# A change to a kernel

A Trainium2 kernel in raw Bass. Each change is traced through the code before it is run; then its result is given, and at the end why.

## The inputs

From the reference program:

~~~python
kernel_name = 'mk_seq_postln_d1_jaxref_r4_2a5f77'
_drawn_inputs = setup_inputs
def setup_inputs(seed: int=0):
    np.random.seed(seed)
    _w = jnp.asarray
    def _L0_attn_setup():
        import jax, jax.numpy as jnp
        import numpy as np
        D_MODEL = 256
        N_HEADS = 16
        KV_HEADS = 4
        D_HEAD = D_MODEL // N_HEADS
        EPS = 1.1920929e-07
        def _rope_factor(n, d_head):
            i = jnp.arange(d_head)
            theta = jnp.power(10000.0, -2.0 * (i // 2).astype(jnp.float32) / d_head)
            pos = jnp.arange(n, dtype=jnp.float32)
            ang = pos[:, None] * theta[None, :]
            cos = jnp.cos(ang)
            sin = jnp.sin(ang) * jnp.where(jnp.arange(n) % 2 == 0, -1.0, 1.0)[:, None]
            return cos + sin
        key = jax.random.key(seed)
        ks = jax.random.split(key, 6)
        b, n = (2, 512)
        s = 1.0 / np.sqrt(D_MODEL)
        return {'x': jax.random.normal(ks[0], (b, n, D_MODEL), dtype=jnp.float32), 'w_q': jax.random.normal(ks[1], (D_MODEL, D_MODEL), dtype=jnp.float32) * s, 'w_k': jax.random.normal(ks[2], (D_MODEL, KV_HEADS * D_HEAD), dtype=jnp.float32) * s, 'w_v': jax.random.normal(ks[3], (D_MODEL, KV_HEADS * D_HEAD), dtype=jnp.float32) * s, 'w_o': jax.random.normal(ks[4], (D_MODEL, D_MODEL), dtype=jnp.float32) * s, 'norm_w': jnp.ones((D_MODEL,), dtype=jnp.float32)}
    _L0_attn_in = _L0_attn_setup()
    def _L0_ffn_setup():
        import jax, jax.numpy as jnp
        import numpy as np
        EPS = 1e-05
        key = jax.random.key(seed)
        kx, kw, kb = jax.random.split(key, 3)
        B, S, K, N = (8, 2048, 256, 256)
        x = jax.random.normal(kx, (B, S, K), dtype=jnp.float32)
        W = jax.random.normal(kw, (N, K), dtype=jnp.float32) * 0.02
        weight_scale = jnp.maximum(jnp.max(jnp.abs(W), axis=1, keepdims=True) / 127.0, EPS)
        weight_int8 = jnp.clip(jnp.round(W / weight_scale), -128, 127).astype(jnp.int8)
        bias = jax.random.normal(kb, (N,), dtype=jnp.float32) * 0.01
        return {'x': x, 'weight_int8': weight_int8, 'weight_scale': weight_scale, 'bias': bias}
    _L0_ffn_in = _L0_ffn_setup()
    _d = {'L0_attn_x': _L0_attn_in['x'], 'L0_attn_w_q': _L0_attn_in['w_q'], 'L0_attn_w_k': _L0_attn_in['w_k'], 'L0_attn_w_v': _L0_attn_in['w_v'], 'L0_attn_w_o': _L0_attn_in['w_o'], 'L0_attn_norm_w': _L0_attn_in['norm_w'], 'L0_ffn_weight_int8': _L0_ffn_in['weight_int8'], 'L0_ffn_weight_scale': _L0_ffn_in['weight_scale'], 'L0_ffn_bias': _L0_ffn_in['bias']}
    _x0 = _d['L0_attn_x']
    _d['L0_attn_x'] = jax.random.normal(jax.random.fold_in(jax.random.key(seed), 1), (8, 1024, 256), dtype=_x0.dtype)
    del _x0
    return _d
def setup_inputs(seed=0):
    import zlib
    import numpy as np
    out = dict(_drawn_inputs(seed))
    spreads = {'L0_attn_norm_w': (1.0, 0.6)}
    factors = {'L0_ffn_bias': 5.845}
    for name, (base, spread) in spreads.items():
        noise = np.random.default_rng([zlib.crc32(name.encode()), seed]).standard_normal(out[name].shape)
        drawn = base * np.exp(spread * noise) if base else spread * noise
        out[name] = jnp.asarray(drawn.astype(out[name].dtype))
    for name, factor in factors.items():
        out[name] = (out[name] * factor).astype(out[name].dtype)
    return out
~~~

## The kernel

This version passes the check below. Parts that the changes do not touch are left out, as marked.

~~~python
P = 128
NB, SEQ, DM = 8, 1024, 256
NH, NKV, DH = 16, 4, 16
TILES = SEQ // P
HALVES = DM // P
UNITS = NH // NKV
CHUNK = 512
NPART = 6
KROWS = NPART * DH
SROWS = KROWS + 3
VW = 32
NEG = -3.0e38
RMS_EPS, LN_EPS, Q_EPS = 1.1920929e-07, 1e-05, 1e-05
MAGIC = 12582912.0
STEPS_OF_UNIT = [(c, kt) for c in range(SEQ // CHUNK) for kt in range(4 * (c + 1))]
UNIT_STEPS = len(STEPS_OF_UNIT)
STEPS = UNITS * UNIT_STEPS
def step_of(n):
    u, s = divmod(n, UNIT_STEPS)
    c, kt = STEPS_OF_UNIT[s]
    q0 = max(0, kt * P - c * CHUNK)
    return u, c, kt, q0, kt >= 4 * c
DIAGS_OF_UNIT = [i for i, (c, kt) in enumerate(STEPS_OF_UNIT) if kt >= 4 * c]
DIAGS = UNITS * len(DIAGS_OF_UNIT)
def diags_before(n):
    u, s = divmod(n, UNIT_STEPS)
    return u * len(DIAGS_OF_UNIT) + sum(d < s for d in DIAGS_OF_UNIT)
# ... lines 28 to 38 left out
MAX_BANKS = max_banks()
NMB = len(MAX_BANKS)
RING = 3
assert UNIT_STEPS * NKV % RING == 0
JRING = 4
SLOTS = NKV
PV_SLOT = 1
OUT_HEAD, JOB_HEAD, SIDE_HEAD = 2, 0, 2
LEADS = [14, 12, 12, 14]
FIRST_LEAD = 10
STEP_ROOM = 384
PE_ROOM = {"xT": 60, "kv": 180, "q": 180, "vT": 60, "out": 60, "sT": 60, "wo": 180}
DVE_ROOM = {"kv": 160, "q": 160, "out": 160, "wo": 400}
MAX_STEP = 8
OUT_STEPS = 2, 6
ST_STEPS = 3, 5, 9, 11
WO_STEPS = 4, 7, 10, 12
XT_STEPS = 13, 15, 16, 17
KV_STEPS = 19, 21
Q_STEPS = 22, 23, 25, 27
VT_STEP = 24
JOBS = {}
def put(step, kind, i, of=0):
    assert step not in JOBS
    JOBS[step] = (kind, i, of)
# ... lines 64 to 80 left out
RESULT_LAG = 6
SUMSQ_STEP = 3
RMS_STEP = 7
SCALE_STEPS = [8, 9, 14, 16]
PART_STEPS = [22, 23, 24, 25, 27, 30]
FIRST_JOBS = [("xT", 0), ("xT", 1), ("xT", 2), ("xT", 3), ("kv", 0), ("kv", 1), ("q", 0), ("q", 1), ("vT", 0),
              ("q", 2), ("q", 3)]
LAST_STEPS = 43, 44, 45, 46
LAST_JOBS = ("sT", 0), ("wo", 0), ("sT", 1), ("wo", 1)
W_LOADS = 6 * HALVES + 1
BUILT, INITS = 3, 2
LN_STEP = 13
NORM_STEP = 18
AMAX_STEP = 21
LAST_MAX = max(JOBS)
assert JOBS[LAST_MAX][0] == "max" and LAST_MAX + 2 < STEPS
NJOB = {"xT": 4, "kv": 2, "q": 4, "vT": 1, "max": UNITS, "out": 2 * UNITS, "sT": 4, "wo": 4}
def banks_at(n, first=False):
    def room(i):
        return CHUNK - step_of(i)[3] + STEP_ROOM + PE_ROOM.get(kind_at(i), 0) - DVE_ROOM.get(kind_at(i - 1), 0)
    def kind_at(i):
        return JOBS[i][0] if i in JOBS else ""
# ... lines 103 to 144 left out
ENTRIES = job_ring()
PLACE = {entry: at for at, entry in enumerate(ENTRIES)}
def attention_ffn(nc, x, w_q, w_k, w_v, w_o, norm_w, w8, wscale, bias, rope, out):
# ... lines 148 to 150 left out
    ALU, ACT, AX = mybir.AluOpType, mybir.ActivationFunctionType, mybir.AxisListType
    F32, BF16, I32 = mybir.dt.float32, mybir.dt.bfloat16, mybir.dt.int32
    with ExitStack() as ctx:
        def sb(name, shape, dt=F32):
            return ctx.enter_context(nc.sbuf_tensor(name, shape, dt))
        def sem(name):
            return ctx.enter_context(nc.semaphore(name))
        rows = sb("rows", [P, NB, TILES, DM])
        w_q_sb = sb("w_q_sb", [P, HALVES, DM])
        w_kv_sb = sb("w_kv_sb", [P, HALVES, P])
        w_o_sb = sb("w_o_sb", [P, HALVES, DM])
        norm_sb = sb("norm_sb", [P, HALVES])
        rope_sb = sb("rope_sb", [P, SEQ])
# ... lines 164 to 175 left out
        inv_rms = sb("inv_rms", [P, TILES])
        junk = sb("junk", [P, 2, DM], BF16)
        xn = sb("xn", [P, 2, 2, DM])
# ... lines 179 to 181 left out
        parts = sb("parts", [P, 2, 3, SEQ], BF16)
        qst = [sb(f"qst{h}", [SROWS, 8, SEQ], BF16) for h in range(HALVES)]
        kst = [sb(f"kst{p}", [SROWS, NKV, SEQ], BF16) for p in range(2)]
# ... lines 185 to 192 left out
        w8_sb = prob[:, 0].bitcast(I32).rearrange("p (h n) w -> p h (n w)", h=HALVES)
# ... lines 194 to 217 left out
        ps_t = ctx.enter_context(nc.psum_tensor("ps_t", [P, RING, CHUNK], F32))
        ps_m = ctx.enter_context(nc.psum_tensor("ps_m", [P, JRING, CHUNK], F32))
        ps_o = ctx.enter_context(nc.psum_tensor("ps_o", [P, CHUNK], F32))
        banks_a = [ps_t[:, 0], ps_t[:, 1], ps_t[:, 2], ps_o[:, :]]
        banks_b = [ps_m[:, g] for g in range(JRING)]
        def ring_bank(kind, b, i):
            return ps_m[:, PLACE[kind, b, i] % JRING]
        def first_bank(n):
            return (banks_a[:3] + banks_b)[n % 7]
        scratch = nc.dram_tensor("scratch", [3, P, 3, SEQ], BF16).ap()
        w_in = sem("w_in")
        x0_in = sem("x0_in")
        x1_in = sem("x1_in")
        x_in = sem("x_in")
        built = sem("built")
        scaled = sem("scaled")
        inited = sem("inited")
        w8T_full = sem("w8T_full")
        w8T_done = sem("w8T_done")
        sumsq_done = sem("sumsq_done")
        rms_done = sem("rms_done")
        xn_done = sem("xn_done")
        full = {k: sem(f"full_{k}") for k in NJOB}
        free = {k: sem(f"free_{k}") for k in NJOB}
        free_v = sem("free_v")
        part1 = sem("part1")
        part2 = sem("part2")
        rest_done = sem("rest_done")
        part3 = sem("part3")
        parts_out = sem("parts_out")
        k_in = sem("k_in")
        q_in = [sem(f"q{u}_in") for u in range(UNITS)]
        first_out = sem("first_out")
        bank_full = sem("bank_full")
        bank_read = sem("bank_read")
        max_done = sem("max_done")
        max_chain = sem("max_chain")
        max_in = sem("max_in")
        scores = sem("scores")
        exped = sem("exped")
# ... lines 258 to 288 left out
        block = ctx.enter_context(nc.Block())
        def every_batch(eng, body):
            for b in range(NB):
                body(b, b % 2, (b - 1) // 2 if b % 2 else b // 2, b == 0, b == NB - 1)
        def wait_apart(eng, semaphore, value):
            if not isinstance(value, int):
                value = eng.to_reg(value)
                eng.wait_ge(w_in, 16)
            eng.wait_ge(semaphore, value)
        def wait_read(eng, kind, i, b):
            eng.wait_ge(free[kind], b * NJOB[kind] + i + 1)
            if kind == "kv":
                eng.wait_ge(free_v, b * NJOB[kind] + i + 1)
        def wait_full(eng, kind, i, b):
            eng.wait_ge(full[kind], b * NJOB[kind] + i + 1)
        @block.sync
        def _(sp):
            sp.dma_start(rows[:, 0], x[0].rearrange("(t p) d -> p t d", p=P)).then_inc(x0_in, 16)
            for h in range(HALVES):
                half = slice(h * P, (h + 1) * P)
                sp.dma_start(w_q_sb[:, h], w_q[half]).then_inc(w_in, 16)
                sp.dma_start(w_kv_sb[:, h, 0:64], w_k[half]).then_inc(w_in, 16)
                sp.dma_start(w_kv_sb[:, h, 64:128], w_v[half]).then_inc(w_in, 16)
                sp.dma_start(w_o_sb[:, h], w_o[half]).then_inc(w_in, 16)
                sp.dma_start(w8_sb[:, h, 0:2 * DM], w8[half].bitcast(I32)).then_inc(w_in, 16)
                sp.dma_start(norm_sb[:, h:h + 1], norm_w[half].rearrange("(p o) -> p o", o=1)).then_inc(w_in, 16)
            sp.dma_start(rope_sb[:, :], rope).then_inc(w_in, 16)
            sp.dma_start(wscale_sb[:, :], wscale.rearrange("n o -> o n").to_broadcast([P, DM])).then_inc(const_in, 16)
            sp.dma_start(bias_sb[:, :], bias.rearrange("(o n) -> o n", o=1).to_broadcast([P, DM])).then_inc(const_in, 16)
            def load_x(batches, landed):
                for b in batches:
                    sp.dma_start(rows[:, b], x[b].rearrange("(t p) d -> p t d", p=P)).then_inc(landed, 16)
            def store_parts(sec, b):
                if b:
                    for landed in ((k_in,), q_in[0:2], q_in[2:4])[sec]:
                        sp.wait_ge(landed, b * 96)
                sp.wait_ge(part3, b * 6 + 2 * sec + 2)
                n = (NKV, 8, 8)[sec] * DH
                sp.dma_start(scratch[sec, 0:n], parts[0:n, sec % 2]).then_inc(parts_out, 16)
            def load_stack(stack, sec, heads, order, b, landed):
                sp.wait_ge(parts_out, b * 48 + 16 * sec + 16)
                for t, part in enumerate(order):
                    src = scratch[sec, heads.start * DH:heads.stop * DH, part].rearrange("(h d) n -> d h n", d=DH)
                    sp.dma_start(stack[t * DH:(t + 1) * DH, heads], src).then_inc(landed, 16)
            Q_ORDER, K_ORDER = (0, 0, 0, 1, 1, 2), (0, 1, 2, 0, 1, 0)
            def load_k(b, par):
                load_stack(kst[par], 0, slice(0, NKV), K_ORDER, b, k_in)
            def load_q(half, b):
                for j, heads in enumerate((slice(0, NKV), slice(NKV, 8))):
                    load_stack(qst[half], 1 + half, heads, Q_ORDER, b, q_in[2 * half + j])
            def load_max(u, b):
                wait_read(sp, "max", u, b)
                h0 = NKV * (u % 2)
                for s in range(3):
                    n = NKV * TILES
                    dst = qst[u // 2][KROWS + s:KROWS + s + 1, h0:h0 + NKV].rearrange("o h (t q) -> o (h t) q", q=P)
                    sp.dma_start(dst, max_rows[n * s:n * (s + 1), :]).then_inc(max_in, 16)
            store_parts(0, 0)
            load_k(0, 0)
            sp.wait_ge(part3, 4)
            for heads, out_ in ((slice(0, NKV), first_out), (slice(NKV, 8), parts_out)):
                at = slice(heads.start * DH, heads.stop * DH)
                sp.dma_start(scratch[1, at], parts[at, 1]).then_inc(out_, 16)
            for heads, out_, value, in_ in ((slice(0, NKV), first_out, 16, q_in[0]), (slice(NKV, 8), parts_out, 32, q_in[1])):
                sp.wait_ge(out_, value)
                for t, part in enumerate(Q_ORDER):
                    src = scratch[1, heads.start * DH:heads.stop * DH, part].rearrange("(h d) n -> d h n", d=DH)
                    sp.dma_start(qst[0][t * DH:(t + 1) * DH, heads], src).then_inc(in_, 16)
            store_parts(2, 0)
            load_x([1], x1_in)
            load_max(0, 0)
            def batch(b, par, prior, first, last):
                if not first:
                    wait_apart(sp, pv_done, b * STEPS)
                load_q(1, b)
                load_max(1, b)
                if first:
                    load_x(range(2, NB // 2), x_in)
                load_max(2, b)
                if first:
                    load_x(range(NB // 2, NB), x_in)
                if not last:
                    store_parts(0, b + 1)
                    load_k(b + 1, 1 - par)
                    store_parts(1, b + 1)
                    wait_apart(sp, pv_done, b * STEPS + 2 * UNIT_STEPS)
                    load_q(0, b + 1)
                load_max(3, b)
                if not last:
                    store_parts(2, b + 1)
                    load_max(0, b + 1)
            every_batch(sp, batch)
            def store_half(g, half):
                sp.wait_ge(o_done, g * 8 + 4 * half + (2 if g == NB - 1 and half else 4))
                if g == NB - 1 and half:
                    sp.wait_ge(o_last, 2)
                tiles = slice(4 * half, 4 * half + 4)
                sp.dma_start(out[g].rearrange("(t p) d -> p t d", p=P)[:, tiles], z[g % 4][:, tiles]).then_inc(z_free[g % 4], 16)
            for g in range(NB):
                store_half(g, 0)
                store_half(g, 1)
            for r in range(4):
                sp.wait_ge(z_free[r], NB // 4 * 32)
        @block.tensor
        def _(pe):
# ... lines 394 to 401 left out
            def job(kind, i, b, par, before, bank_, tail=False):
                if kind == "vT":
                    wait_apart(pe, free["kv"], b * 2 + 2)
                    pe.wait_ge(free_v, b * 2 + 2)
                if before:
                    wait_read(pe, *before)
                if kind == "xT":
                    pe.wait_ge(xn_done, b * 4 + i + 1)
                    for h in range(HALVES):
                        for t in range(2):
                            last = pe.transpose(bank_[:, (2 * h + t) * P:(2 * h + t + 1) * P],
                                                xn[:, i % 2, t, h * P:(h + 1) * P], ident[:, :])
                elif kind == "kv":
                    wait_read(pe, "xT", 3, b)
                    for h in range(HALVES):
                        last = pe.matmul(bank_, w_kv_sb[:, h], xnT[:, h, i * CHUNK:(i + 1) * CHUNK],
                                         start=h == 0, stop=h == HALVES - 1)
                elif kind == "q":
                    half, c = divmod(i, 2)
                    for h in range(HALVES):
                        last = pe.matmul(bank_, w_q_sb[:, h, half * P:(half + 1) * P],
                                         xnT[:, h, c * CHUNK:(c + 1) * CHUNK], start=h == 0, stop=h == HALVES - 1)
                elif kind == "vT":
                    for t in range(TILES):
                        last = pe.transpose(bank_[:, t * 64:(t + 1) * 64], qkv[64:128, 0, t * P:(t + 1) * P],
                                            ident[64:128, 64:128])
                elif kind == "max":
                    pe.wait_ge(max_chain, (b * UNITS + i) * 4 + 4)
                    last = pe.transpose(bank_.bitcast(BF16)[0:3 * NKV * TILES, 0:P],
                                        max_parts[:, :, :].rearrange("p s n -> p (s n)"), ident_bf[:, :])
                elif kind == "out":
                    pe.wait_ge(o_read, b * 8 + i + 1)
                    for t in range(4):
                        last = pe.transpose(bank_[:, t * P:(t + 1) * P], o_sb[:, t * P:(t + 1) * P], ident[:, :])
                elif kind == "sT":
                    wait_read(pe, "out", 6 if isinstance(b, int) and b == NB - 1 and i < 2 else 7, b)
                    for h in range(HALVES):
                        for t in range(2):
                            last = pe.transpose(bank_[:, (2 * h + t) * P:(2 * h + t + 1) * P],
                                                s_sb[:, 2 * i + t, h * P:(h + 1) * P], ident[:, :])
                elif kind == "wo":
                    wait_read(pe, "sT", i, b)
                    for t in range(2):
                        for h in range(HALVES):
                            last = pe.matmul(bank_[:, t * DM:(t + 1) * DM], (xnT[:, h, i * 2 * P:] if tail else sT[:, h])[:, t * P:(t + 1) * P],
                                             w_o_sb[:, h], start=h == 0, stop=h == HALVES - 1)
                last.then_inc(full[kind], 1)
            def bank(b, par, i):
                u, k = divmod(i, NMB)
                qt, heads, k0, length, _ = MAX_BANKS[k]
                if i % NMB == 0:
                    if u == 0:
                        pe.wait_ge(k_in, b * 96 + 96)
                    pe.wait_ge(q_in[u], b * 96 + 96)
                ring = ring_bank("bank", b, i)
                wait_place("bank", b, i)
                for n, j in enumerate(heads):
                    last = pe.matmul(ring[:, n * length:(n + 1) * length],
                                     qst[u // 2][0:KROWS, NKV * (u % 2) + j, qt * P:(qt + 1) * P],
                                     kst[par][0:KROWS, j, k0:k0 + length], start=True, stop=True)
                last.then_inc(bank_full, 1)
# ... lines 463 to 483 left out
                        wait_read(pe, "vT", 0, b)
                for j in range(NKV):
                    last = pe.matmul(ps_o[VW * j:VW * (j + 1), q0:CHUNK], vst[par][:, kt, j], prob[:, n % 3, j, q0:CHUNK],
                                     start=kt == 0, stop=kt == 4 * c + 3)
                last.then_inc(pv_done, 1)
            pe.wait_ge(built, 2)
            pe.wait_ge(scaled, 4)
            for n, (kind, i) in enumerate(FIRST_JOBS):
                job(kind, i, 0, 0, (*FIRST_JOBS[n - 7], 0) if n >= 7 else None, first_bank(n))
            pe.wait_ge(built, BUILT)
            for h in range(HALVES):
                for g in range(HALVES):
                    last = pe.transpose(ps_o[:, :].bitcast(BF16)[:, (2 * h + g) * P:(2 * h + g + 1) * P],
                                        w8_bf[:, g, h * P:(h + 1) * P], ident_bf[:, :])
            last.then_inc(w8T_full, 1)
            before = ("q", 3, 0)
            wait_read(pe, *before)
            pe.wait_ge(inited, INITS)
            for i in range(NMB + FIRST_LEAD):
                bank(0, 0, i)
                if i == NMB + 3:
                    wait_place("max", 0, 0)
                    job("max", 0, 0, 0, None, ring_bank("max", 0, 0))
            for head in range(NKV):
                scores_t(0, 0, 0, head)
            def batch(b, par, prior, first, last):
                jobs = jobs_of(b, first, last)
                for n in range(STEPS):
                    for slot in range(SLOTS):
                        if n + 1 < STEPS:
                            scores_t(b, par, n + 1, slot)
                        elif not last:
                            scores_t(b + 1, 1 - par, 0, slot)
                        if slot == PV_SLOT:
                            if n:
                                times_v(b, par, n - 1)
                            elif not first:
                                times_v(b - 1, 1 - par, STEPS - 1)
                        for i in banks_at(n, first)[slot]:
                            if i < UNITS * NMB:
                                bank(b, par, i)
                            elif not last:
                                bank(b + 1, 1 - par, i - UNITS * NMB)
                    if n in jobs:
                        kind, i, of, other = jobs[n]
                        wait_place(kind, of, i)
                        job(kind, i, of, par ^ other, None, ring_bank(kind, of, i))
# ... lines 531 to 567 left out
        @block.scalar
        def _(act):
            def sumsq_pair(i, b, second):
                if second:
                    pass
                elif isinstance(b, int) and b == 0:
                    act.wait_ge(x0_in, 16)
                else:
                    if isinstance(b, int) and b == 1:
                        act.wait_ge(x1_in, 16)
                    else:
                        act.wait_ge(x_in, 16 * (NB - 2))
                    if i == 0:
                        act.wait_ge(rms_done, b)
                t = 2 * i + second
                if t >= 2 or not (isinstance(b, int) and b == 0):
                    act.wait_ge(sumsq_done, b * 8 + t - 1)
                act.activation(junk[:, t % 2], rows[:, b, t], ACT.Square, accum_out=sumsq[:, t:t + 1]).then_inc(sumsq_done, 1)
            def job(kind, i, b, par, bank_, tail=False):
                if kind not in ("xT", "kv", "vT", "max", "sT"):
                    return
                wait_full(act, kind, i, b)
                later = not (isinstance(b, int) and b == 0)
                if kind == "xT":
                    if later and i == 0:
                        wait_full(act, "q", 3, b - 1)
                    act.activation(xnT[:, :, 2 * i * P:2 * (i + 1) * P], bank_.rearrange("p (h n) -> p h n", h=HALVES),
                                   ACT.Copy).then_inc(free["xT"], 1)
                elif kind == "kv":
                    if later and i == 0:
                        act.wait_ge(rest_done, b * 6)
                        wait_full(act, "vT", 0, b - 1)
                    act.activation(qkv[64:128, 0, i * CHUNK:(i + 1) * CHUNK], bank_[64:128], ACT.Copy).then_inc(free_v, 1)
                elif kind == "vT":
                    act.activation(vst[par][:, :, :, 0:DH], bank_.rearrange("p (t j d) -> p t j d", t=TILES, d=DH),
                                   ACT.Copy).then_inc(free["vT"], 1)
                elif kind == "max":
                    if not (isinstance(b, int) and b == 0 and i == 0):
                        act.wait_ge(max_in, (b * UNITS + i) * 48)
                    act.activation(max_rows[:, :], bank_.bitcast(BF16)[0:3 * NKV * TILES, 0:P], ACT.Copy).then_inc(free["max"], 1)
                elif kind == "sT":
                    if not tail and not (isinstance(b, int) and b == 0 and i == 0):
                        act.wait_ge(full["wo"], b * 4 + i)
                    act.activation(xnT[:, :, i * 2 * P:(i + 1) * 2 * P] if tail else sT[:, :, :], bank_.rearrange("p (h n) -> p h n", h=HALVES),
                                   ACT.Copy).then_inc(free["sT"], 1)
            def first_part(h, b):
                sec, c = divmod(h, 2)
                if sec == 0:
                    act.wait_ge(free["kv"], b * 2 + c + 1)
                    act.wait_ge(free_v, b * 2 + c + 1)
                else:
                    act.wait_ge(free["q"], b * 4 + h - 1)
                if c == 0 and (sec == 2 or not (isinstance(b, int) and b == 0)):
                    act.wait_ge(parts_out, b * 48 + (0, -16, 16)[sec])
                cols = slice(c * CHUNK, (c + 1) * CHUNK)
                act.activation(parts[:, sec % 2, 0, cols], qkv[:, sec % 2, cols], ACT.Copy).then_inc(part1, 1)
            def second_part(h, b):
                sec, c = divmod(h, 2)
                act.wait_ge(rest_done, b * 6 + h + 1)
                cols = slice(c * CHUNK, (c + 1) * CHUNK)
                act.activation(parts[:, sec % 2, 1, cols], rest[:, cols], ACT.Copy).then_inc(part2, 1)
            def exp(b, n, head):
                u, c, kt, q0, _ = step_of(n)
# ... lines 631 to 634 left out
                act.activation(prob[:, n % 3, head, q0:CHUNK], ps_t[:, i % RING, q0:CHUNK], ACT.Exp,
                               scale=DH ** -0.5).then_inc(exped, 1)
            def read_output(b, i):
                u, c = divmod(i, 2)
                act.wait_ge(pv_done, b * STEPS + u * UNIT_STEPS + (4, UNIT_STEPS)[c])
                if not (isinstance(b, int) and b == 0 and i == 0):
                    act.wait_ge(full["out"], b * 8 + i)
                act.activation(o_sb[:, :], ps_o[:, :], ACT.Copy).then_inc(o_read, 1)
            def normalise(b, t, half=0):
                if t % 4 == 0:
                    act.wait_ge(ln_chain, b * 3 + 3 * half + 3)
                act.activation(rows[:, b, t], resid[:, t], ACT.Identity, scale=rstd[:, t:t + 1],
                               bias=shift[:, t:t + 1]).then_inc(y_done, 1)
            for i in range(4):
                sumsq_pair(i, 0, False)
                sumsq_pair(i, 0, True)
            def split_section(sec):
                for part in (first_part, second_part):
                    for h in (2 * sec, 2 * sec + 1):
                        part(h, 0)
            for n, (kind, i) in enumerate(FIRST_JOBS):
                job(kind, i, 0, 0, first_bank(n))
                if (kind, i) == ("kv", 1):
                    split_section(0)
                if (kind, i) == ("q", 1):
                    split_section(1)
            split_section(2)
            act.wait_ge(w8T_full, 1)
            act.activation(w8T[:, :, :], ps_o[:, :].bitcast(BF16)[:, 0:4 * P].rearrange("p (h n) -> p h n", h=HALVES),
                           ACT.Copy).then_inc(w8T_done, 1)
            job("max", 0, 0, 0, ring_bank("max", 0, 0))
            def batch(b, par, prior, first, last):
                jobs = jobs_of(b, first, last)
                for n in range(STEPS):
                    u, s = divmod(n, UNIT_STEPS)
                    for head in range(NKV):
                        exp(b, n, head)
                        if head == OUT_HEAD:
                            if s == 5:
                                read_output(b, 2 * u)
                            if s == 1 and u:
                                read_output(b, 2 * u - 1)
                            if n == 1 and not first:
                                read_output(b - 1, 7)
                        if head == JOB_HEAD and n - 2 in jobs:
                            kind, i, of, other = jobs[n - 2]
                            job(kind, i, of, par ^ other, ring_bank(kind, of, i))
                        if not last and head in (SIDE_HEAD, 3) and 0 <= n - SUMSQ_STEP < 4:
                            sumsq_pair(n - SUMSQ_STEP, b + 1, head == 3)
                        if not last and head == SIDE_HEAD and n - 1 in PART_STEPS:
                            second_part(PART_STEPS.index(n - 1), b + 1)
                        if not last and head == 3 and n in PART_STEPS:
                            first_part(PART_STEPS.index(n), b + 1)
                        if not first and head in (SIDE_HEAD, 3) and 0 <= n - NORM_STEP < 4:
                            normalise(b - 1, 2 * (n - NORM_STEP) + (head == 3))
# ... lines 690 to 736 left out
        def _(dve):
            def job(kind, i, b, par, bank_):
                if kind not in ("kv", "q", "out", "wo"):
                    return
                wait_full(dve, kind, i, b)
                if kind == "kv":
                    if i == 0 and not (isinstance(b, int) and b == 0):
                        dve.wait_ge(rest_done, b * 6)
                    cols = slice(i * CHUNK, (i + 1) * CHUNK)
                    dve.tensor_tensor(qkv[0:64, 0, cols], bank_[0:64], rope_sb[0:64, cols], ALU.mult).then_inc(free["kv"], 1)
                elif kind == "q":
                    half, c = divmod(i, 2)
                    cols = slice(c * CHUNK, (c + 1) * CHUNK)
                    if i == 2:
                        dve.wait_ge(rest_done, b * 6 + 2)
                        wait_full(dve, "vT", 0, b)
                    dve.tensor_tensor(qkv[:, 1 - half, cols], bank_, rope_sb[:, cols], ALU.mult).then_inc(free["q"], 1)
                elif kind == "out":
                    u, c = divmod(i, 2)
                    o = bank_.rearrange("p (t j w) -> p t j w", t=4, w=VW)
                    if b or i:
                        dve.wait_ge(free["out"], b * 8 + i)
                    dve.reciprocal(denom_inv[:, :, :], o[:, :, :, DH]).then_inc(denom, 1)
                    dve.wait_ge(denom, b * 8 + i + 1)
                    dst = s_sb[:, 4 * c:4 * c + 4, 4 * DH * u:4 * DH * (u + 1)].rearrange("p t (j d) -> p t j d", d=DH)
                    dve.tensor_tensor(dst, o[:, :, :, 0:DH], denom_inv[:, :, :].unsqueeze(3).broadcast_to([P, 4, NKV, DH]),
                                      ALU.mult).then_inc(free["out"], 1)
                elif kind == "wo":
                    if i == 0 and not (isinstance(b, int) and b == 0):
                        dve.wait_ge(y_done, b * 8)
                    dve.scalar_tensor_tensor(out=resid[:, 2 * i:2 * i + 2], in0=rows[:, b, 2 * i:2 * i + 2], scalar=2.0,
                                             in1=bank_.rearrange("p (t n) -> p t n", t=2), op0=ALU.mult,
                                             op1=ALU.add).then_inc(free["wo"], 1)
                    wait_read(dve, "wo", i, b)
                    for t in (2 * i, 2 * i + 1):
                        last = dve.bn_stats(stats[:, t], resid[:, t])
                    last.then_inc(stats_done, 1)
                    if i == 0 and not (isinstance(b, int) and b == 0):
                        wait_apart(dve, ln_chain, b * 3)
                    wait_apart(dve, stats_done, b * 4 + i + 1)
                    for t in (2 * i, 2 * i + 1):
                        last = dve.bn_aggr(mean_var[:, t], stats[:, t])
                    last.then_inc(mv_done, 1)
            def bank(b, i):
                u, k = divmod(i, NMB)
                qt, heads, k0, length, diag = MAX_BANKS[k]
                wait_apart(dve, bank_full, b * UNITS * NMB + i + 1)
                if k == 0 and not (isinstance(b, int) and b == 0 and i == 0):
                    wait_apart(dve, max_done, b * UNITS + u)
                n = len(heads)
                view = ring_bank("bank", b, i)[:, 0:n * length].rearrange("p (j k) -> p j k", j=n)
                table = maxes[:, :, :].rearrange("p (j t) s -> p j t s", j=NKV)[:, heads[0]:heads[0] + n, qt]
                if diag:
                    if i >= 2 or b:
                        dve.wait_ge(bank_read, b * UNITS * NMB + i - 1)
                    for m in range(n):
                        last = dve.tensor_tensor_reduce(masked[:, i % 2, m * length:(m + 1) * length], view[:, m, :],
                                                        causal[:, CHUNK - length:CHUNK], 1.0, NEG, ALU.add, ALU.max,
                                                        table[:, m, 1:2])
                else:
                    last = dve.tensor_reduce(table[:, :, 0:1], view, AX.X, ALU.max)
                last.then_inc(bank_read, 1)
                if k == NMB - 1:
                    dve.wait_ge(bank_read, b * UNITS * NMB + i + 1)
                    if not (isinstance(b, int) and b == 0 and u == 0):
                        dve.wait_ge(max_chain, (b * UNITS + u) * 4)
                    dve.tensor_reduce(minus_max[:, :], maxes[:, :, :], AX.X, ALU.max, negate=True).then_inc(max_done, 1)
# ... lines 804 to 815 left out
            def remainder(h, b):
# ... lines 817 to 819 left out
                if h >= 2 or not (isinstance(b, int) and b == 0):
                    dve.wait_ge(part3, b * 6 + h - 1)
                dve.tensor_tensor(rest[:, cols], qkv[:, sec % 2, cols], parts[:, sec % 2, 0, cols], ALU.subtract).then_inc(rest_done, 1)
            def third_part(h, b):
                sec, c = divmod(h, 2)
                cols = slice(c * CHUNK, (c + 1) * CHUNK)
                dve.wait_ge(part2, b * 6 + h + 1)
                dve.tensor_tensor(parts[:, sec % 2, 2, cols], rest[:, cols], parts[:, sec % 2, 1, cols], ALU.subtract).then_inc(part3, 1)
            dve.wait_ge(w_in, W_LOADS * 16)
            for h in range(HALVES):
                for w in (w_q_sb, w_kv_sb):
                    dve.tensor_scalar(w[:, h], w[:, h], norm_sb[:, h:h + 1], None, ALU.mult).then_inc(scaled, 1)
            for p in range(2):
                dve.memset(vst[p][:, :, :, DH:VW], 0.0)
                dve.memset(kst[p][KROWS:SROWS, :, :], 1.0)
            dve.memset(maxes[:, :, :], NEG)
            dve.memset(magic_sb[:, :], MAGIC)
            dve.memset(minus_magic[:, :], -MAGIC)
            dve.memset(amax[:, :], 0.0).then_inc(inited, 1)
            dve.wait_ge(inited, 1)
            for p in range(2):
                last = dve.memset(vst[p][:, :, :, DH:DH + 1], 1.0)
            last.then_inc(inited, 1)
            for n, (kind, i) in enumerate(FIRST_JOBS):
                job(kind, i, 0, 0, first_bank(n))
                if (kind, i) in (("kv", 1), ("q", 1), ("q", 3)):
                    h = 2 * (("kv", 1), ("q", 1), ("q", 3)).index((kind, i))
                    remainder(h, 0)
                    remainder(h + 1, 0)
                    third_part(h, 0)
# ... lines 850 to 852 left out
            def batch(b, par, prior, first, last):
                jobs = jobs_of(b, first, last)
                for n in range(STEPS):
                    if n - 1 in jobs:
                        kind, i, of, other = jobs[n - 1]
                        job(kind, i, of, par ^ other, ring_bank(kind, of, i))
                    for slot in range(SLOTS):
                        for i in banks_at(n, first)[slot]:
                            if i < UNITS * NMB:
                                bank(b, i)
                            elif not last:
                                bank(b + 1, i - UNITS * NMB)
                    if not first and 0 <= n - AMAX_STEP < 4:
                        row_amax(n - AMAX_STEP, b - 1)
# ... lines 867 to 926 left out
        def _(pool):
# ... lines 928 to 937 left out
            def rms(b):
                wait_apart(pool, sumsq_done, b * 8 + 8)
                pool.tensor_scalar(meansq[:, :], sumsq[:, :], 1.0 / DM, RMS_EPS, ALU.mult, ALU.add).then_inc(rms_chain, 1)
                pool.wait_ge(rms_chain, b + 1)
                pool.tensor_tensor(inv_rms[:, :], meansq[:, :], minus_half[:, :], ALU.pow).then_inc(rms_done, 1)
            def scale_rows(i, b):
                if i == 0:
                    pool.wait_ge(rms_done, b + 1)
                if i >= 2 or not (isinstance(b, int) and b == 0):
                    pool.wait_ge(full["xT"], b * 4 + i - 1)
                t = slice(2 * i, 2 * i + 2)
                pool.tensor_tensor(xn[:, i % 2], rows[:, b, t], inv_rms[:, t].unsqueeze(2).broadcast_to([P, 2, DM]),
                                   ALU.mult).then_inc(xn_done, 1)
# ... lines 951 to 962 left out
            def split_max(b, u):
                n = b * UNITS + u
                if not (isinstance(b, int) and b == 0 and u == 0):
                    wait_apart(pool, full["max"], n)
                wait_apart(pool, max_done, n + 1)
                pool.tensor_copy(max_parts[:, 0], minus_max[:, :]).then_inc(max_chain, 1)
                pool.wait_ge(max_chain, n * 4 + 1)
                pool.tensor_tensor(max_rest[:, :], minus_max[:, :], max_parts[:, 0], ALU.subtract).then_inc(max_chain, 1)
                wait_apart(pool, max_chain, n * 4 + 2)
                pool.tensor_copy(max_parts[:, 1], max_rest[:, :]).then_inc(max_chain, 1)
                pool.wait_ge(max_chain, n * 4 + 3)
                pool.tensor_tensor(max_parts[:, 2], max_rest[:, :], max_parts[:, 1], ALU.subtract).then_inc(max_chain, 1)
            def layer_norm(mv, out_rstd, out_shift, chain, done, value, ready, n, parts_done, tiles=slice(0, TILES)):
                wait_apart(pool, done, value)
                pool.tensor_scalar(var_eps[:, tiles], mv[:, tiles, 1], LN_EPS, None, ALU.add).then_inc(chain, 1)
                pool.wait_ge(chain, n * 3 + 1)
                for sem_, value in ready:
                    pool.wait_ge(sem_, value)
                pool.tensor_tensor(out_rstd[:, tiles], var_eps[:, tiles], minus_half[:, tiles], ALU.pow).then_inc(chain, 1)
                pool.wait_ge(chain, n * 3 + 2)
                pool.tensor_tensor(minus_mean[:, tiles], mv[:, tiles, 0], out_rstd[:, tiles], ALU.mult).then_inc(ln_part, 1)
                wait_apart(pool, ln_part, parts_done)
                pool.tensor_scalar(out_shift[:, tiles], minus_mean[:, tiles], -1.0, 0.0, ALU.mult, ALU.add).then_inc(chain, 1)
            def first_norm(b):
                layer_norm(mean_var, rstd, shift, ln_chain, mv_done, b * 4 + 4,
                           () if isinstance(b, int) and b == 0 else ((y_done, b * 8),), b, b + 1)
            def mask(b, n):
                u, c, kt, q0, _ = step_of(n)
                wait_apart(pool, exped, (b * STEPS + n + 1) * NKV)
                block_ = prob[:, n % 3, :, q0:q0 + P]
                pool.affine_select(out=block_, in_=block_, compare_op=ALU.is_ge, fill=0.0, base=0,
                                   pattern=[[0, NKV], [1, P]], channel_multiplier=-1).then_inc(maskd, 1)
            rms(0)
            for i in range(4):
                scale_rows(i, 0)
            pool.wait_ge(w_in, W_LOADS * 16)
            pool.tensor_copy(w8_bf[:, :, :], w8_sb[:, :, 0:2 * DM].rearrange("p h (n w) -> p h n w", w=2)[:, :, :, 0]).then_inc(built, 1)
            split_max(0, 0)
            def batch(b, par, prior, first, last):
                for n in range(STEPS):
                    u, s = divmod(n, UNIT_STEPS)
                    if step_of(n)[4]:
                        mask(b, n)
                    if s == MAX_STEP:
                        if u < UNITS - 1:
                            split_max(b, u + 1)
                        elif not last:
                            split_max(b + 1, 0)
                    if not last:
                        if n == RMS_STEP:
                            rms(b + 1)
                        if n in SCALE_STEPS:
                            scale_rows(SCALE_STEPS.index(n), b + 1)
                        if n in PART_STEPS:
                            remainder(PART_STEPS.index(n), b + 1)
                        if n - 1 in PART_STEPS:
                            third_part(PART_STEPS.index(n - 1), b + 1)
                    if not first and n == LN_STEP + 1:
                        first_norm(b - 1)
            every_batch(pool, batch)
            b = NB - 1
            def add_bias(g, i):
                pool.tensor_tensor(y_bias[:, i].rearrange("p (t n) -> p t n", t=2), rows[:, g, 2 * i:2 * i + 2],
                                   bias_sb[:, :].unsqueeze(1).broadcast_to([P, 2, DM]), ALU.add).then_inc(biased, 1)
            for half in range(2):
                layer_norm(mean_var, rstd, shift, ln_chain, mv_done, b * 4 + 2 * half + 2, ((y_done, b * 8),), b + half,
# ... lines 1029 to 1045 left out
            def second_norm(g):
                layer_norm(z_mean_var[g % 2], z_rstd[g % 2], z_shift[g % 2], fln_chain, z_mv, g * 4 + 4,
                           ((o_done, (g - 1) * 8),) if g >= 2 else (), g, NB + g + 2)
            every_batch(pool, ffn)
_INS = ["L0_attn_x", "L0_attn_w_q", "L0_attn_w_k", "L0_attn_w_v", "L0_attn_w_o", "L0_attn_norm_w",
        "L0_ffn_weight_int8", "L0_ffn_weight_scale", "L0_ffn_bias"]
def rope_table():
# ... lines 1053 to 1056 left out
    return np.ascontiguousarray(np.tile((np.cos(ang) + np.sin(ang) * sign).T, (P // DH, 1)).astype(np.float32))
def kernel(**inputs):
# ... lines 1059 to 1066 left out
        if a.dtype.kind in "iu":
            laid_out[name] = a.astype(_np.int64)
    laid_out["rope"] = rope_table()
    for name, a in laid_out.items():
        arrays[f"in_{name}_dram"] = a
        args.append(nc.dram_tensor(f"in_{name}_dram", a.shape, _mybir.dt.from_np(a.dtype), kind="ExternalInput").ap())
    args.append(nc.dram_tensor("out_0_dram", (NB, SEQ, DM), _mybir.dt.float32, kind="ExternalOutput").ap())
# ... lines 1074 to 1077 left out
~~~

## The check

Each version is built for the chip and then run in the instruction-level simulator with its race detector on. The run must end, and the outputs must be finite and agree with the reference within bounds. A version can fail by a data race, a semaphore race, a deadlock, NaN or inf, wrong values, a read of memory that it has not written, or a refusal by the build. The simulator fills memory that was never written with NaN and refuses most reads of bytes that still belong to an earlier tile.

## Change 1, to the kernel above

~~~diff
--- before.py
+++ after.py
@@ -87,7 +87,7 @@
               ("q", 2), ("q", 3)]
 LAST_STEPS = 43, 44, 45, 46
 LAST_JOBS = ("sT", 0), ("wo", 0), ("sT", 1), ("wo", 1)
-W_LOADS = 6 * HALVES + 1
+W_LOADS = 4 * HALVES
 BUILT, INITS = 3, 2
 LN_STEP = 13
 NORM_STEP = 18
@@ -226,7 +226,10 @@
             return (banks_a[:3] + banks_b)[n % 7]
         scratch = nc.dram_tensor("scratch", [3, P, 3, SEQ], BF16).ap()
         w_in = sem("w_in")
-        x0_in = sem("x0_in")
+        x0_in = [sem(f"x0_in{p}") for p in range(2)]
+        rope_in = sem("rope_in")
+        wo_in = sem("wo_in")
+        w8_in = sem("w8_in")
         x1_in = sem("x1_in")
         x_in = sem("x_in")
         built = sem("built")
@@ -237,6 +240,7 @@
         sumsq_done = sem("sumsq_done")
         rms_done = sem("rms_done")
         xn_done = sem("xn_done")
+        xn_odd = sem("xn_odd")
         full = {k: sem(f"full_{k}") for k in NJOB}
         free = {k: sem(f"free_{k}") for k in NJOB}
         free_v = sem("free_v")
@@ -248,6 +252,7 @@
         k_in = sem("k_in")
         q_in = [sem(f"q{u}_in") for u in range(UNITS)]
         first_out = sem("first_out")
+        first_k_out = sem("first_k_out")
         bank_full = sem("bank_full")
         bank_read = sem("bank_read")
         max_done = sem("max_done")
@@ -295,6 +300,11 @@
                 value = eng.to_reg(value)
                 eng.wait_ge(w_in, 16)
             eng.wait_ge(semaphore, value)
+        def wait_stored(eng, count):
+            if count == 1:
+                eng.wait_ge(first_k_out, 16)
+            else:
+                eng.wait_ge(parts_out, 16 * count - 16)
         def wait_read(eng, kind, i, b):
             eng.wait_ge(free[kind], b * NJOB[kind] + i + 1)
             if kind == "kv":
@@ -303,16 +313,14 @@
             eng.wait_ge(full[kind], b * NJOB[kind] + i + 1)
         @block.sync
         def _(sp):
-            sp.dma_start(rows[:, 0], x[0].rearrange("(t p) d -> p t d", p=P)).then_inc(x0_in, 16)
+            for p in range(2):
+                t = slice(4 * p, 4 * p + 4)
+                sp.dma_start(rows[:, 0, t], x[0].rearrange("(t p) d -> p t d", p=P)[:, t]).then_inc(x0_in[p], 16)
+            sp.dma_start(rope_sb[:, :], rope).then_inc(rope_in, 16)
             for h in range(HALVES):
                 half = slice(h * P, (h + 1) * P)
-                sp.dma_start(w_q_sb[:, h], w_q[half]).then_inc(w_in, 16)
-                sp.dma_start(w_kv_sb[:, h, 0:64], w_k[half]).then_inc(w_in, 16)
-                sp.dma_start(w_kv_sb[:, h, 64:128], w_v[half]).then_inc(w_in, 16)
-                sp.dma_start(w_o_sb[:, h], w_o[half]).then_inc(w_in, 16)
-                sp.dma_start(w8_sb[:, h, 0:2 * DM], w8[half].bitcast(I32)).then_inc(w_in, 16)
-                sp.dma_start(norm_sb[:, h:h + 1], norm_w[half].rearrange("(p o) -> p o", o=1)).then_inc(w_in, 16)
-            sp.dma_start(rope_sb[:, :], rope).then_inc(w_in, 16)
+                sp.dma_start(w8_sb[:, h, 0:2 * DM], w8[half].bitcast(I32)).then_inc(w8_in, 16)
+                sp.dma_start(w_o_sb[:, h], w_o[half]).then_inc(wo_in, 16)
             sp.dma_start(wscale_sb[:, :], wscale.rearrange("n o -> o n").to_broadcast([P, DM])).then_inc(const_in, 16)
             sp.dma_start(bias_sb[:, :], bias.rearrange("(o n) -> o n", o=1).to_broadcast([P, DM])).then_inc(const_in, 16)
             def load_x(batches, landed):
@@ -324,9 +332,9 @@
                         sp.wait_ge(landed, b * 96)
                 sp.wait_ge(part3, b * 6 + 2 * sec + 2)
                 n = (NKV, 8, 8)[sec] * DH
-                sp.dma_start(scratch[sec, 0:n], parts[0:n, sec % 2]).then_inc(parts_out, 16)
+                sp.dma_start(scratch[sec, 0:n], parts[0:n, sec % 2]).then_inc(parts_out if b or sec else first_k_out, 16)
             def load_stack(stack, sec, heads, order, b, landed):
-                sp.wait_ge(parts_out, b * 48 + 16 * sec + 16)
+                wait_stored(sp, b * 3 + sec + 1)
                 for t, part in enumerate(order):
                     src = scratch[sec, heads.start * DH:heads.stop * DH, part].rearrange("(h d) n -> d h n", d=DH)
                     sp.dma_start(stack[t * DH:(t + 1) * DH, heads], src).then_inc(landed, 16)
@@ -344,12 +352,11 @@
                     dst = qst[u // 2][KROWS + s:KROWS + s + 1, h0:h0 + NKV].rearrange("o h (t q) -> o (h t) q", q=P)
                     sp.dma_start(dst, max_rows[n * s:n * (s + 1), :]).then_inc(max_in, 16)
             store_parts(0, 0)
-            load_k(0, 0)
             sp.wait_ge(part3, 4)
             for heads, out_ in ((slice(0, NKV), first_out), (slice(NKV, 8), parts_out)):
                 at = slice(heads.start * DH, heads.stop * DH)
                 sp.dma_start(scratch[1, at], parts[at, 1]).then_inc(out_, 16)
-            for heads, out_, value, in_ in ((slice(0, NKV), first_out, 16, q_in[0]), (slice(NKV, 8), parts_out, 32, q_in[1])):
+            for heads, out_, value, in_ in ((slice(0, NKV), first_out, 16, q_in[0]), (slice(NKV, 8), parts_out, 16, q_in[1])):
                 sp.wait_ge(out_, value)
                 for t, part in enumerate(Q_ORDER):
                     src = scratch[1, heads.start * DH:heads.stop * DH, part].rearrange("(h d) n -> d h n", d=DH)
@@ -406,7 +413,10 @@
                 if before:
                     wait_read(pe, *before)
                 if kind == "xT":
-                    pe.wait_ge(xn_done, b * 4 + i + 1)
+                    if b:
+                        pe.wait_ge(xn_done, b * 4 + i - 1)
+                    else:
+                        pe.wait_ge((xn_done, xn_odd)[i % 2], i // 2 + 1)
                     for h in range(HALVES):
                         for t in range(2):
                             last = pe.transpose(bank_[:, (2 * h + t) * P:(2 * h + t + 1) * P],
@@ -487,8 +497,9 @@
                                      start=kt == 0, stop=kt == 4 * c + 3)
                 last.then_inc(pv_done, 1)
             pe.wait_ge(built, 2)
-            pe.wait_ge(scaled, 4)
             for n, (kind, i) in enumerate(FIRST_JOBS):
+                if (kind, i) == ("kv", 0):
+                    pe.wait_ge(scaled, 4)
                 job(kind, i, 0, 0, (*FIRST_JOBS[n - 7], 0) if n >= 7 else None, first_bank(n))
             pe.wait_ge(built, BUILT)
             for h in range(HALVES):
@@ -499,6 +510,7 @@
             before = ("q", 3, 0)
             wait_read(pe, *before)
             pe.wait_ge(inited, INITS)
+            pe.wait_ge(wo_in, 32)
             for i in range(NMB + FIRST_LEAD):
                 bank(0, 0, i)
                 if i == NMB + 3:
@@ -571,7 +583,7 @@
                 if second:
                     pass
                 elif isinstance(b, int) and b == 0:
-                    act.wait_ge(x0_in, 16)
+                    act.wait_ge(x0_in[i // 2], 16)
                 else:
                     if isinstance(b, int) and b == 1:
                         act.wait_ge(x1_in, 16)
@@ -618,7 +630,7 @@
                 else:
                     act.wait_ge(free["q"], b * 4 + h - 1)
                 if c == 0 and (sec == 2 or not (isinstance(b, int) and b == 0)):
-                    act.wait_ge(parts_out, b * 48 + (0, -16, 16)[sec])
+                    wait_stored(act, b * 3 + (0, -1, 1)[sec])
                 cols = slice(c * CHUNK, (c + 1) * CHUNK)
                 act.activation(parts[:, sec % 2, 0, cols], qkv[:, sec % 2, cols], ACT.Copy).then_inc(part1, 1)
             def second_part(h, b):
@@ -645,6 +657,12 @@
                     act.wait_ge(ln_chain, b * 3 + 3 * half + 3)
                 act.activation(rows[:, b, t], resid[:, t], ACT.Identity, scale=rstd[:, t:t + 1],
                                bias=shift[:, t:t + 1]).then_inc(y_done, 1)
+            for h in range(HALVES):
+                half = slice(h * P, (h + 1) * P)
+                act.dma_start(w_q_sb[:, h], w_q[half]).then_inc(w_in, 16)
+                act.dma_start(w_kv_sb[:, h, 0:64], w_k[half]).then_inc(w_in, 16)
+                act.dma_start(w_kv_sb[:, h, 64:128], w_v[half]).then_inc(w_in, 16)
+                act.dma_start(norm_sb[:, h:h + 1], norm_w[half].rearrange("(p o) -> p o", o=1)).then_inc(w_in, 16)
             for i in range(4):
                 sumsq_pair(i, 0, False)
                 sumsq_pair(i, 0, True)
@@ -658,6 +676,10 @@
                     split_section(0)
                 if (kind, i) == ("q", 1):
                     split_section(1)
+            act.wait_ge(first_k_out, 16)
+            for t, part in enumerate((0, 1, 2, 0, 1, 0)):
+                keys = scratch[0, 0:NKV * DH, part].rearrange("(h d) n -> d h n", d=DH)
+                act.dma_start(kst[0][t * DH:(t + 1) * DH, 0:NKV], keys).then_inc(k_in, 16)
             split_section(2)
             act.wait_ge(w8T_full, 1)
             act.activation(w8T[:, :, :], ps_o[:, :].bitcast(BF16)[:, 0:4 * P].rearrange("p (h n) -> p h n", h=HALVES),
@@ -825,10 +847,6 @@
                 cols = slice(c * CHUNK, (c + 1) * CHUNK)
                 dve.wait_ge(part2, b * 6 + h + 1)
                 dve.tensor_tensor(parts[:, sec % 2, 2, cols], rest[:, cols], parts[:, sec % 2, 1, cols], ALU.subtract).then_inc(part3, 1)
-            dve.wait_ge(w_in, W_LOADS * 16)
-            for h in range(HALVES):
-                for w in (w_q_sb, w_kv_sb):
-                    dve.tensor_scalar(w[:, h], w[:, h], norm_sb[:, h:h + 1], None, ALU.mult).then_inc(scaled, 1)
             for p in range(2):
                 dve.memset(vst[p][:, :, :, DH:VW], 0.0)
                 dve.memset(kst[p][KROWS:SROWS, :, :], 1.0)
@@ -840,6 +858,18 @@
             for p in range(2):
                 last = dve.memset(vst[p][:, :, :, DH:DH + 1], 1.0)
             last.then_inc(inited, 1)
+            dve.wait_ge(w_in, W_LOADS * 16)
+            for h in range(HALVES):
+                for w in (w_q_sb, w_kv_sb):
+                    dve.tensor_scalar(w[:, h], w[:, h], norm_sb[:, h:h + 1], None, ALU.mult).then_inc(scaled, 1)
+            for i in (1, 3):
+                dve.wait_ge(rms_done, 1)
+                if i == 3:
+                    dve.wait_ge(full["xT"], 2)
+                t = slice(2 * i, 2 * i + 2)
+                dve.tensor_tensor(xn[:, 1], rows[:, 0, t], inv_rms[:, t].unsqueeze(2).broadcast_to([P, 2, DM]),
+                                  ALU.mult).then_inc(xn_odd, 1)
+            dve.wait_ge(rope_in, 16)
             for n, (kind, i) in enumerate(FIRST_JOBS):
                 job(kind, i, 0, 0, first_bank(n))
                 if (kind, i) in (("kv", 1), ("q", 1), ("q", 3)):
@@ -993,9 +1023,9 @@
                 pool.affine_select(out=block_, in_=block_, compare_op=ALU.is_ge, fill=0.0, base=0,
                                    pattern=[[0, NKV], [1, P]], channel_multiplier=-1).then_inc(maskd, 1)
             rms(0)
-            for i in range(4):
-                scale_rows(i, 0)
-            pool.wait_ge(w_in, W_LOADS * 16)
+            scale_rows(0, 0)
+            scale_rows(2, 0)
+            pool.wait_ge(w8_in, 32)
             pool.tensor_copy(w8_bf[:, :, :], w8_sb[:, :, 0:2 * DM].rearrange("p h (n w) -> p h n w", w=2)[:, :, :, 0]).then_inc(built, 1)
             split_max(0, 0)
             def batch(b, par, prior, first, last):
~~~

### Trace

1. Hunks in order.
- `W_LOADS` goes from 13 to 8.
- `x0_in` becomes two semaphores. `rope_in`, `wo_in`, `w8_in`, `xn_odd` and `first_k_out` are new.
- `wait_stored` is new.
- SP loads `rows[:, 0]` in two halves, then rope, w8 and w_o on their own semaphores.
- `store_parts(0, 0)` increments `first_k_out`. `load_stack` uses `wait_stored`. `load_k(0, 0)` goes, and the q_in[1] load waits `parts_out` 16.
- PE: the `xT` waits change, `scaled` moves to before `kv` 0, and a `wo_in` wait is added.
- ACT: `x0_in[i // 2]`, `wait_stored` in `first_part`, eight weight DMAs, and six key DMAs into `kst[0]`.
- DVE: weight scaling moves after the memsets, two `xn[:, 1]` products and a `rope_in` wait are added.
- Pool: `scale_rows` 0 and 2 only for batch 0, and a `w8_in` wait.

2. `w_in`: does 128 mean every weight? ACT issues, for each of two halves, w_q, w_k, w_v and norm_w, four DMAs of 16: 2 x 4 x 16 = 128 = `W_LOADS * 16`. DVE waits for the full total, the only safe value by the Trainium skill's DMA page, where intermediate counts say nothing. The `wait_apart` use of `w_in` at 16 runs only for a non-int value, and `every_batch` passes Python ints. Closed.

3. Loads that left `w_in`. Rope is read by DVE in `kv` and `q`; `dve.wait_ge(rope_in, 16)` stands before the job loop, with one DMA. w8 has two DMAs and `pool.wait_ge(w8_in, 32)`. w_o has two DMAs and `pe.wait_ge(wo_in, 32)` before any `bank`, hence before `wo`. `w_q_sb` and `w_kv_sb` reach PE through `scaled` 4, waited just before `kv` 0, the first job that reads either; `xT` reads only `xn` and `ident`. `w8_sb` overlays `prob[:, 0]`: does an exp overwrite it before Pool's copy? PE waits `built` 3 before the w8 transposes and hence before the first scores, which exp needs. Closed.

4. Can `built` reach 2 through the w8 copy instead of the identities? The other increments are in left-out lines. The copy follows `scale_rows(2, 0)`, which waits `full["xT"]` 1, and PE gives that only after `built` 2. So the copy is the third increment.

5. x halves. `sumsq_pair` i=0,1 covers tiles 0..3 and waits `x0_in[0]`; i=2,3 covers tiles 4..7 and waits `x0_in[1]`. The SP slices are 0:4 and 4:8. Pool's `rms(0)` waits `sumsq_done` 8, so `rms_done` 1 implies both halves landed. DVE waits `rms_done` 1 before reading `rows[:, 0, t]` and `inv_rms`. Every byte has a writer that is waited for.

6. `xn` in batch 0. Pool writes slot 0 for i=0 (`xn_done` 1); for i=2 it waits `full["xT"]` 1 and gives `xn_done` 2. DVE writes slot 1 for i=1 (`xn_odd` 1); for i=3 it waits `full["xT"]` 2 (job 1 has read slot 1) and gives `xn_odd` 2. PE asks `i // 2 + 1`: 1, 1, 2, 2 on alternating semaphores. Correct.
Batch 1: Pool has 2 counts, so its i-th product gives 3+i, while PE asks 4+i-1 = 3+i. Batch 7: after 2 + 6*4 = 26, i=3 gives 30 and PE asks 28+3-1 = 30. Reuse: `scale_rows(0, 1)` waits `full["xT"]` 3 (job 2, slot 0), and i=1 waits 4 (job 3, slot 1, DVE's data). Closed.

7. `inv_rms` now has a reader on another engine. Does `rms(1)` on Pool overwrite it too early? It runs at n=7 of batch 0, after `mask` 0, which waits `exped` 4. That exp follows ACT's `xT` 3 job, which waits `full["xT"]` 4, after `xn_odd` 2. The DVE read is ordered first.

8. Does the new order on DVE form a cycle? DVE does memsets, then `w_in` (ACT issues these DMAs first, without a wait), then scaling, `rms_done` (ACT sums, Pool), product 1, `full["xT"]` 2, product 3, rope, jobs. PE needs `xn_done` 1 and `xn_odd` 1 for `xT` 0 and 1, and neither wants `scaled`. PE then needs `xn_done` 2 from Pool, whose wait is `full["xT"]` 1. `kv` needs `scaled` 4, already given. No cycle. The four scalings and both products have SBUF operands starting at partition 0, so the two-quadrant hang does not arise.

9. Parts counting. Batch 0 now gives `first_k_out` 16, `parts_out` 16 (section 1, heads 4..7) and 32 (section 2). SP's q_in[1] wait of 16 is right. `load_stack` section 2, b=0: count 3, 32. b=1: counts 4, 5, 6 give 48, 64, 80; the stores bring 48, 64, 80. Batch 7 section 2: count 24 asks 368, and 32 + 7*48 = 368. Each of these waits precedes the next increment on SP, so no later store can fill an earlier count.
ACT: section 2, b=0: count 1, `first_k_out` 16, so the section 0 store has read `parts[:, 0]`. b=1 section 0: count 3, 32, section 2's store. b=1 section 1: count 2, 16; the other half store went to `first_out`, waited by SP before q_in[0], which PE waits for before any bank, long before step 24 on ACT. Closed.

10. Keys from ACT. Order (0, 1, 2, 0, 1, 0) equals `K_ORDER`; the destination is rows 0..95 of `kst[0]`, while DVE's memset covers 96..98, so they are disjoint. The scratch read follows `act.wait_ge(first_k_out, 16)`. Six DMAs bring `k_in` to 96, PE's figure for b=0. Two issuers now raise `k_in`: can SP's batch 1 keys fill PE's wait of 96? `store_parts(0, 1)` waits `k_in` 96 before `load_k(1, 1)`, so no. The same wait guards scratch[0] from overwrite.

11. Can ACT stall on `first_k_out`? It needs `part3` 2, made by DVE after ACT's `split_section(0)`, which precedes. SP's q stores need `part3` 4, after `split_section(1)`, also earlier. `store_parts(2, 0)` needs section 2, which ACT does after issuing the DMAs and without waiting for `k_in`. PE's first banks wait for the key loads and section 1's q loads, and ACT's `max` job comes afterwards. No cycle. DVE lines 850 to 852 and the Pool remainder and third part are left out; the printed waits on them keep their counts.

12. Legality: ACT may issue plain HWDGE DMAs with no cast; the copies keep the dtypes that SP used. SBUF does not grow, and the named list gains only a few semaphores. `half`, `t` and `part` set in the ACT body are shadowed by parameters or locals in the printed helpers.

13. Weighing: no fault was found. The riskiest new access is ACT's key load into `kst[0]`, with `k_in` shared between issuers; `act.wait_ge(first_k_out, 16)` and SP's `k_in` wait in `store_parts` close it. Next is the `xn` split, closed by `full["xT"]` 2 and the shifted `b * 4 + i - 1`. The remaining doubt is in left-out lines that might use an old count. The forecast is a pass.

Verdict before the run: it passes the check (chance of passing: 88 in 100).

### Result

The version passed the check. It also gave the right result on a Trainium2 chip.

## Why change 1 passed

A near version failed with a semaphore race:

~~~text
SemaphoreRace: SP (I-65) increments semaphore 138:parts_out from 16 to 32 and is not ordered after Activation (I-10533)'s wait for it >= 16, which can be met by SP (I-62) (incremented it to 16) and also by this update: on hardware the wait may pass after either.
~~~

From that version to this one:

~~~diff
--- before.py
+++ after.py
@@ -253,4 +253,5 @@
         q_in = [sem(f"q{u}_in") for u in range(UNITS)]
         first_out = sem("first_out")
+        first_k_out = sem("first_k_out")
         bank_full = sem("bank_full")
         bank_read = sem("bank_read")
@@ -300,4 +301,9 @@
                 eng.wait_ge(w_in, 16)
             eng.wait_ge(semaphore, value)
+        def wait_stored(eng, count):
+            if count == 1:
+                eng.wait_ge(first_k_out, 16)
+            else:
+                eng.wait_ge(parts_out, 16 * count - 16)
         def wait_read(eng, kind, i, b):
             eng.wait_ge(free[kind], b * NJOB[kind] + i + 1)
@@ -327,7 +333,7 @@
                 sp.wait_ge(part3, b * 6 + 2 * sec + 2)
                 n = (NKV, 8, 8)[sec] * DH
-                sp.dma_start(scratch[sec, 0:n], parts[0:n, sec % 2]).then_inc(parts_out, 16)
+                sp.dma_start(scratch[sec, 0:n], parts[0:n, sec % 2]).then_inc(parts_out if b or sec else first_k_out, 16)
             def load_stack(stack, sec, heads, order, b, landed):
-                sp.wait_ge(parts_out, b * 48 + 16 * sec + 16)
+                wait_stored(sp, b * 3 + sec + 1)
                 for t, part in enumerate(order):
                     src = scratch[sec, heads.start * DH:heads.stop * DH, part].rearrange("(h d) n -> d h n", d=DH)
@@ -351,5 +357,5 @@
                 at = slice(heads.start * DH, heads.stop * DH)
                 sp.dma_start(scratch[1, at], parts[at, 1]).then_inc(out_, 16)
-            for heads, out_, value, in_ in ((slice(0, NKV), first_out, 16, q_in[0]), (slice(NKV, 8), parts_out, 32, q_in[1])):
+            for heads, out_, value, in_ in ((slice(0, NKV), first_out, 16, q_in[0]), (slice(NKV, 8), parts_out, 16, q_in[1])):
                 sp.wait_ge(out_, value)
                 for t, part in enumerate(Q_ORDER):
@@ -625,5 +631,5 @@
                     act.wait_ge(free["q"], b * 4 + h - 1)
                 if c == 0 and (sec == 2 or not (isinstance(b, int) and b == 0)):
-                    act.wait_ge(parts_out, b * 48 + (0, -16, 16)[sec])
+                    wait_stored(act, b * 3 + (0, -1, 1)[sec])
                 cols = slice(c * CHUNK, (c + 1) * CHUNK)
                 act.activation(parts[:, sec % 2, 0, cols], qkv[:, sec % 2, cols], ACT.Copy).then_inc(part1, 1)
@@ -671,5 +677,5 @@
                 if (kind, i) == ("q", 1):
                     split_section(1)
-            act.wait_ge(parts_out, 16)
+            act.wait_ge(first_k_out, 16)
             for t, part in enumerate((0, 1, 2, 0, 1, 0)):
                 keys = scratch[0, 0:NKV * DH, part].rearrange("(h d) n -> d h n", d=DH)
~~~

The easiest place to break was the first key load, now issued by ACT. With `load_k(0, 0)` removed, SP no longer waits for the key store before sending the section 1 store of heads 4 to 7.

In the near version both stores raised `parts_out`, and ACT waited `act.wait_ge(parts_out, 16)` before the key load; `first_part(4, 0)` then asked for the same 16, and the message does not say which of the two waits it names. The message says SP (I-65) takes it from 16 to 32 with no order after ACT's wait, which SP (I-62) also meets. By SP's program order, I-62, which brings the count to 16, is the key store, and I-65, which brings it to 32, is that second store. The rule is the message's: a second increment that can also meet a wait must be ordered after that wait, or after the increments that the wait counted. The Trainium skill's DMA page gives the harm: two DMAs in flight on one semaphore can fill the count before the first has landed. ACT could then read `scratch[0]` too early (not run on a chip).

Here `parts_out if b or sec else first_k_out` gives the key store its own semaphore with one increment, and `act.wait_ge(first_k_out, 16)` can be met only by it. The other counts drop by 16 through `wait_stored` and the value 16 for `q_in[1]`. In the kernel before the change, SP's own wait in `load_k(0, 0)` ordered the key store before the next `parts_out` store.

The trace in hindsight. The forecast was right. Steps 9 and 10 decided it: 16 and 32 for batch 0, 48, 64 and 80 for batch 1, and 32 + 7*48 = 368 all recount, as do six key DMAs giving 96. Their argument has a gap: "Each of these waits precedes the next increment on SP" covers the stores counted on `parts_out`, and ACT's wait on `first_k_out` is not tested against a later store. What closes it is that `first_k_out` has one increment; the trace quotes that wait but not this reason, and ranks `k_in` as the risk. Steps 4 and 11 rested partly on left-out lines: the other `built` increments and DVE's lines. The pass settles those doubts for the checker; the stated chip run gave the right result.

To carry over. When a DMA consumer moves to another engine and the old issuer's wait goes with it, check whether a later DMA on the same semaphore can now fill the count; if so, the awaited DMA needs its own semaphore, or the later DMA needs an order after the wait or after the awaited DMA's increment, or the wait has to ask for the full total of both.
